# Two chained cross-attention layers with residuals and layer normalisation

A Trainium2 kernel in raw Bass, and a series of changes to it. Each change is traced through the code, then its result is given.

The kernel runs 64 sequences through two cross-attention layers, each with a residual, and normalises the result. Products of query and key weights, and of value and output weights, are formed once in a prologue, and fp32 operands are split into a high and a low f32r part whose three cross products are summed in PSUM. Each engine has its own instruction stream with a prologue, a few unrolled bodies, a `Fori` of thirteen trips with four bodies each, and a tail; a body works on several sequences at different stages. `E0` and the first layer's result in `R` are transposed in 32×32 blocks on the vector engine and reassembled through the DRAM buffers `E0_dram` and `y_dram`. Every cross-engine order is a counting semaphore, and `Seq.count` and `Seq.landed` turn a sequence number into the value to wait for.

## The inputs

The reference program's inputs, by name, type and shape:

~~~text
x: float32 [64, 256, 512]
ctx_512: float32 [64, 256, 256]
L0_xattn_Wq: float32 [512, 512]
L0_xattn_bq: float32 [512]
L0_xattn_Wk: float32 [256, 512]
L0_xattn_bk: float32 [512]
L0_xattn_Wv: float32 [256, 512]
L0_xattn_bv: float32 [512]
L0_xattn_Wo: float32 [512, 512]
L0_xattn_bo: float32 [512]
L1_xattn_Wq: float32 [512, 512]
L1_xattn_bq: float32 [512]
L1_xattn_Wk: float32 [256, 512]
L1_xattn_bk: float32 [512]
L1_xattn_Wv: float32 [256, 512]
L1_xattn_bv: float32 [512]
L1_xattn_gamma: float32 [512]
L1_xattn_beta: float32 [512]
~~~

## The kernel

This version passes the check below.

~~~python
import concourse.bass as bass
from concourse import mybir
from contextlib import ExitStack
P = 128
NSEQ, S, D, L = 64, 256, 512, 256
H = 512
DT, LT, HT, ST = D // P, L // P, H // P, S // P
XW, CW = DT * S, LT * S
SCALE = float(H) ** -0.5
EPS = 1e-6
LOOP_FROM, LOOP_TRIPS = 4, 13
NB = P // 32
class Seq:
    def __init__(self, k, base=None):
        self.k, self.base = k, base
    def plus(self, d):
        return Seq(self.k + d, self.base)
    def there(self):
        return self.base is not None or 0 <= self.k < NSEQ
    def count(self, each=1, of=0, back=0):
        c = each * (self.k - back) + of + 1
        return c if self.base is None else 4 * each * self.base + c
    def landed(self, buffers, back=0):
        c = 16 * ((self.k - back) // buffers + 1)
        return c if self.base is None else 16 * (4 // buffers) * self.base + c
    def index(self):
        return self.k if self.base is None else 4 * self.base + self.k
def build(nc, x, packed, WqT0, bq0, WkT0, WvT0, bv0, Wo0, bo0, WqT1, WkT1, bk1, Wv1, bv1, gamma, beta, out):
    f32, f32r = mybir.dt.float32, mybir.dt.float32r
    ALU, ACT, AX = mybir.AluOpType, mybir.ActivationFunctionType, mybir.AxisListType
    x_v = x.rearrange("n (p q) d -> n p (q d)", q=ST)
    o_v = out.rearrange("n (p q) d -> n p (q d)", q=ST)
    with ExitStack() as stack:
        def sb(name, shape, dt=f32, where=stack):
            return where.enter_context(nc.sbuf_tensor(name, shape, dt))
        def split(name, shape):
            return [sb(name + "_hi", shape, f32r), sb(name + "_lo", shape, f32r)]
        def sem(name):
            return stack.enter_context(nc.semaphore(name))
        ident = sb("ident", [P, P])
        A0 = split("A0", [P, DT, L])
        Bv = split("Bv", [P, LT, D])
        A1 = split("A1", [P, DT, L])
        V1 = split("V1", [P, LT, D])
        pick = sb("pick", [P, P], f32r)
        bvK = sb("bvK", [P, D], f32r)
        row = sb("row", [P, D])
        row_hi = sb("row_hi", [P, D], f32r)
        less = sb("less", [P, 1])
        c0 = sb("c0", [P, LT])
        gamma_b = sb("gamma_b", [P, D])
        beta_b = sb("beta_b", [P, D])
        bcol = sb("bcol", [P, 3, HT])
        half = sb("half", [P, ST])
        WqT0_s = sb("WqT0_s", [P, HT, D])
        WkT0_s = sb("WkT0_s", [P, HT, L])
        WkT1_s = sb("WkT1_s", [P, HT, L])
        Wv1_s = sb("Wv1_s", [P, LT, D])
        with ExitStack() as early:
            WqT1_s = sb("WqT1_s", [P, HT, D], where=early)
            WvT0_s = sb("WvT0_s", [P, HT, L], where=early)
            Wo0_s = sb("Wo0_s", [P, HT, D], where=early)
        Y = [sb(f"Y{n}", [P, ST, D]) for n in range(2)]
        w = split("w", [P, ST, S])
        wcT = split("wcT", [P, LT, S])
        junk = [sb(f"junk{n}", [P, D]) for n in range(ST)]
        IN = [sb(f"IN{n}", [P, XW + 2 * CW]) for n in range(2)]
        xT = split("xT", [P, DT, S])
        cTs = [split(f"cT{n}", [P, LT, S]) for n in range(4)]
        Cs = [split(f"C{n}", [P, ST, L]) for n in range(4)]
        R = [sb(f"R{n}", [P, ST, D]) for n in range(4)]
        uT = split("uT", [P, LT, S])
        vT = split("vT", [P, LT, S])
        PcT = split("PcT", [P, LT, S])
        E0 = sb("E0", [P, ST, S])
        E0_blk = sb("E0_blk", [P, NB, ST * LT, 32])
        PT_raw = sb("PT_raw", [P, NB * ST, LT, 32])
        PT = split("PT", [P, ST * LT, P])
        y_blk = sb("y_blk", [P, NB, ST * DT, 32])
        yT_raw = sb("yT_raw", [P, NB * ST, DT, 32])
        yT = split("yT", [P, ST * DT, P])
        gcol = [sb(f"gcol{n}", [P, ST]) for n in range(2)]
        gT = sb("gT", [P, 1, S])
        w_los = sb("w_los", [P, S], f32r)
        srow = sb("srow", [P, S], f32r)
        nmax0, Z0 = sb("nmax0", [P, ST]), sb("Z0", [P, ST])
        rz0 = [sb(f"rz0{n}", [P, ST]) for n in range(2)]
        nmax1, Z1, rz1 = sb("nmax1", [P, ST]), sb("Z1", [P, ST]), sb("rz1", [P, ST])
        stats = sb("stats", [P, ST, 6])
        mv = sb("mv", [P, ST, 2])
        ve, nmu, rstd, nmr = (sb(n, [P, ST]) for n in ("ve", "nmu", "rstd", "nmr"))
        E0_dram = nc.dram_tensor("E0_dram", (NB, 32, NB, ST * LT * 32), f32, kind="Internal").ap()
        y_dram = nc.dram_tensor("y_dram", (NB, 32, NB, ST * DT * 32), f32, kind="Internal").ap()
        bank = [stack.enter_context(nc.psum_tensor(f"bank{n}", [P, 512], f32)) for n in range(8)]
        g_bank = s_bank = bank[0]
        Pc_bank = v_bank = bank[1]
        u_bank = bank[2]
        g1_b = bank[3]
        S0_bank = wc_bank = bank[4]
        S1_bank = bank[5]
        out_bank = pred_bank = bank[6:8]
        w_in = [sem(f"w_in{n}") for n in range(7)]
        b_in, const_set, pick_set = sem("b_in"), sem("const_set"), sem("pick_set")
        su_full, su_hi, su_lo = sem("su_full"), sem("su_hi"), sem("su_lo")
        in_in = [sem(f"in_in{n}") for n in range(2)]
        x_in = [sem(f"x_in{n}") for n in range(4)]
        y_out = [sem(f"y_out{n}") for n in range(2)]
        xT_hi, xT_lo, cT_hi, cT_lo = sem("xT_hi"), sem("xT_lo"), sem("cT_hi"), sem("cT_lo")
        C_hi, C_lo = sem("C_hi"), sem("C_lo")
        u_full, u_hi, u_lo = sem("u_full"), sem("u_hi"), sem("u_lo")
        S0_full, nmax0_set, E0_set, rz0_set = sem("S0_full"), sem("nmax0_set"), sem("E0_set"), sem("rz0_set")
        E0_blk_set, E0_out, PT_in = sem("E0_blk_set"), sem("E0_out"), sem("PT_in")
        PT_hi, PT_lo = sem("PT_hi"), sem("PT_lo")
        Pc_full, Pc_hi, Pc_lo = sem("Pc_full"), sem("Pc_hi"), sem("Pc_lo")
        out_full, x1_set = sem("out_full"), sem("x1_set")
        g_set, g_full, gT_set = sem("g_set"), sem("g_full"), sem("gT_set")
        y_blk_set, y_blk_out, yT_in = sem("y_blk_set"), sem("y_blk_out"), sem("yT_in")
        yT_hi, yT_lo = sem("yT_hi"), sem("yT_lo")
        v_full, v_hi, v_lo = sem("v_full"), sem("v_hi"), sem("v_lo")
        S1_full, S1_sum, nmax1_set, E1_set = sem("S1_full"), sem("S1_sum"), sem("nmax1_set"), sem("E1_set")
        rz1_set, w_hi, w_lo, w_los_set = sem("rz1_set"), sem("w_hi"), sem("w_lo"), sem("w_los_set")
        s_full, s_hi, s_lo = sem("s_full"), sem("s_hi"), sem("s_lo")
        wc_full, wc_hi, wc_lo = sem("wc_full"), sem("wc_hi"), sem("wc_lo")
        pred_full, x2_set = sem("pred_full"), sem("x2_set")
        stats_set, mv_step, mv_set = sem("stats_set"), sem("mv_step"), sem("mv_set")
        norm_step, norm_set = sem("norm_step"), sem("norm_set")
        Y_set, Y_mul, Y_done = sem("Y_set"), sem("Y_mul"), sem("Y_done")
        def fp(ap):
            return ap.bitcast(f32)
        def flat(t):
            return t[:, :, :].rearrange("p a b -> p (a b)")
        def flat4(t):
            return t[:, :, :, :].rearrange("p a b c -> p (a b c)")
        def by_q(t, k):
            return t[:, :, :].rearrange("p (q k) t -> p q k t", q=ST)[:, :, k, :]
        def raw(t):
            return t[:, :, :, :].rearrange("p (i q) k t -> p i (q k) t", q=ST).rearrange("p i c t -> p c i t")
        def blocks(t):
            return t[:, :, :].rearrange("p c (i t) -> p c i t", i=NB)
        def first(engine, semaphore, value):
            if not isinstance(value, int) or value > 0:
                engine.wait_ge(semaphore, value)
        block = stack.enter_context(nc.Block())
        @block.sync
        def _(sp):
            def weights(dst, src, n):
                sp.dma_start(dst[:, :, :], src).then_inc(w_in[n], 16)
            def load_IN(n):
                if not n.there():
                    return
                first(sp, xT_lo, n.count(back=2))
                first(sp, cT_lo, n.count(back=2))
                first(sp, C_lo, n.count(back=2))
                sp.dma_start(IN[n.k % 2][:, :], packed[n.index()]).then_inc(in_in[n.k % 2], 16)
            def load_x(n):
                if not n.there():
                    return
                first(sp, Y_set, n.count(2, 1, back=4))
                sp.dma_start(flat(R[n.k % 4]), x_v[n.index()]).then_inc(x_in[n.k % 4], 16)
            def move_E0(n):
                if not n.there():
                    return
                sp.wait_ge(E0_blk_set, n.count())
                for i in range(NB):
                    sp.dma_start(E0_dram[:, :, i, :].rearrange("a m x -> m a x"),
                                 E0_blk[32 * i:32 * i + 32, :, :, :].rearrange("p a c t -> p a (c t)")
                                 ).then_inc(E0_out, 16)
                sp.wait_ge(E0_out, n.count(64, 63))
                sp.dma_start(flat4(PT_raw), E0_dram.rearrange("a m i x -> (a m) (i x)")).then_inc(PT_in, 16)
            def move_y(n):
                if not n.there():
                    return
                sp.wait_ge(y_blk_set, n.count())
                for i in range(NB):
                    sp.dma_start(y_dram[:, :, i, :].rearrange("a d x -> d a x"),
                                 y_blk[32 * i:32 * i + 32, :, :, :].rearrange("p a c t -> p a (c t)")
                                 ).then_inc(y_blk_out, 16)
                sp.wait_ge(y_blk_out, n.count(64, 63))
                sp.dma_start(flat4(yT_raw), y_dram.rearrange("a d i x -> (a d) (i x)")).then_inc(yT_in, 16)
            def store(n):
                if not n.there():
                    return
                sp.wait_ge(Y_done, n.count())
                sp.dma_start(o_v[n.index()], flat(Y[n.k % 2])).then_inc(y_out[n.k % 2], 16)
            weights(WqT0_s, WqT0, 0)
            weights(WkT0_s, WkT0, 1)
            load_IN(Seq(0))
            weights(WvT0_s, WvT0, 2)
            weights(Wo0_s, Wo0, 3)
            load_IN(Seq(1))
            weights(WqT1_s, WqT1, 4)
            weights(WkT1_s, WkT1, 5)
            load_x(Seq(0))
            weights(Wv1_s, Wv1, 6)
            load_x(Seq(1))
            load_IN(Seq(2))
            move_E0(Seq(0))
            load_IN(Seq(3))
            move_E0(Seq(1))
            load_IN(Seq(4))
            move_y(Seq(0))
            move_E0(Seq(2))
            move_y(Seq(1))
            def body(r):
                load_IN(r.plus(5))
                load_x(r.plus(2))
                store(r.plus(-2))
                move_E0(r.plus(3))
                move_y(r.plus(2))
            for r in range(0, LOOP_FROM):
                body(Seq(r))
            with sp.Fori(0, LOOP_TRIPS) as j:
                for k in range(4):
                    body(Seq(LOOP_FROM + k, j))
            for r in range(LOOP_FROM + 4 * LOOP_TRIPS, NSEQ + 2):
                body(Seq(r))
            sp.wait_ge(y_out[0], 16 * (NSEQ // 2))
            sp.wait_ge(y_out[1], 16 * (NSEQ // 2))
        @block.tensor
        def _(pe):
            def product(dst, stat, mov, k, first=True):
                for t in range(k):
                    for n, (a, b) in enumerate(((0, 0), (0, 1), (1, 0))):
                        last = nc.tensor.matmul(dst, stat(a, t), mov(b, t), start=(first and t == 0 and n == 0),
                                                stop=(t == k - 1 and n == 2))
                return last
            def cols(bank, t):
                return bank[:, t * S:(t + 1) * S]
            def u_(n):
                if not n.there():
                    return
                pe.wait_ge(xT_lo, n.count())
                first(pe, u_lo, n.count(2, 1, back=1))
                for l in range(LT):
                    last = product(cols(u_bank, l), lambda a, t: A0[a][:, t, l * P:(l + 1) * P],
                                   lambda b, t: xT[b][:, t, :], DT)
                last.then_inc(u_full, 1)
            def S0_(n):
                if not n.there():
                    return
                pe.wait_ge(u_lo, n.count(2, 1))
                pe.wait_ge(cT_lo, n.count())
                first(pe, E0_set, n.count(back=1))
                first(pe, wc_lo, n.count(back=4))
                for q in range(ST):
                    last = product(cols(S0_bank, q), lambda a, t: uT[a][:, t, q * P:(q + 1) * P],
                                   lambda b, t: cTs[n.k % 4][b][:, t, :], LT)
                last.then_inc(S0_full, 1)
            def Pc_(n):
                if not n.there():
                    return
                pe.wait_ge(PT_lo, n.count())
                pe.wait_ge(C_lo, n.count())
                first(pe, v_lo, n.count(back=2))
                for l in range(LT):
                    last = product(cols(Pc_bank, l), lambda a, t: Cs[n.k % 4][a][:, t, l * P:(l + 1) * P],
                                   lambda b, t: by_q(PT[b], t), ST)
                last.then_inc(Pc_full, 1)
            def out_(n, q):
                if not n.there():
                    return
                if q == 0:
                    pe.wait_ge(Pc_lo, n.count())
                first(pe, x1_set, n.count(2, q, back=1))
                first(pe, x2_set, n.count(2, q, back=3))
                product(out_bank[q][:, :], lambda a, t: PcT[a][:, t, q * P:(q + 1) * P],
                        lambda b, t: Bv[b][:, t, :], LT).then_inc(out_full, 1)
            def v_(n):
                if not n.there():
                    return
                pe.wait_ge(yT_lo, n.count())
                if n.plus(1).there():
                    pe.wait_ge(Pc_lo, n.plus(1).count())
                else:
                    pe.wait_ge(v_lo, n.count(back=1))
                for l in range(LT):
                    last = product(cols(v_bank, l), lambda a, t: A1[a][:, t, l * P:(l + 1) * P],
                                   lambda b, t: by_q(yT[b], t), DT)
                last.then_inc(v_full, 1)
            def g_(n):
                if not n.there():
                    return
                pe.wait_ge(g_set, n.count(2, 1))
                first(pe, s_lo, n.count(back=1))
                for q in range(ST):
                    last = nc.tensor.transpose(g_bank[:, q * P:(q + 1) * P],
                                               gcol[n.k % 2][:, q:q + 1].to_broadcast([P, P]), ident[:, :])
                last.then_inc(g_full, 1)
            def S1_(n):
                if not n.there():
                    return
                pe.wait_ge(v_lo, n.count())
                first(pe, w_lo, n.count(back=1))
                for m in range(ST):
                    last = product(cols(S1_bank, m), lambda a, t: cTs[n.k % 4][a][:, t, m * P:(m + 1) * P],
                                   lambda b, t: vT[b][:, t, :], LT)
                last.then_inc(S1_full, 1)
            def s_(n):
                if not n.there():
                    return
                pe.wait_ge(w_los_set, n.count())
                pe.wait_ge(gT_set, n.count())
                for t, part in enumerate((w[0][:, 0, :], w[0][:, 1, :], w_los[:, :])):
                    last = nc.tensor.matmul(s_bank[:, 0:S], pick[:, :], part, start=(t == 0), stop=(t == 2))
                last.then_inc(s_full, 1)
            def wc_(n):
                if not n.there():
                    return
                if n.plus(3).there():
                    pe.wait_ge(E0_set, n.plus(3).count())
                else:
                    pe.wait_ge(wc_lo, n.count(back=1))
                for l in range(LT):
                    last = product(cols(wc_bank, l), lambda a, t: Cs[n.k % 4][a][:, t, l * P:(l + 1) * P],
                                   lambda b, t: w[b][:, t, :], ST)
                last.then_inc(wc_full, 1)
            def pred_(n, q):
                if not n.there():
                    return
                if q == 0:
                    pe.wait_ge(s_lo, n.count())
                    pe.wait_ge(wc_lo, n.count())
                if n.plus(2).there():
                    pe.wait_ge(x1_set, n.plus(2).count(2, q))
                else:
                    pe.wait_ge(x2_set, n.count(2, q, back=1))
                dst = pred_bank[q][:, :]
                nc.tensor.matmul(dst, srow[:, q * P:(q + 1) * P], bvK[:, :], start=True, stop=False)
                product(dst, lambda a, t: wcT[a][:, t, q * P:(q + 1) * P], lambda b, t: V1[b][:, t, :], LT,
                        first=False).then_inc(pred_full, 1)
            def A_half(dst, WqT, WkT, n):
                for k in (0, 1):
                    d = 2 * n + k
                    for h in range(HT):
                        last = nc.tensor.matmul(dst[:, k * L:(k + 1) * L], WqT[:, h, d * P:(d + 1) * P],
                                                WkT[:, h, :], start=(h == 0), stop=(h == HT - 1))
                last.then_inc(su_full, 1)
            def over_h(dst, stat, mov):
                for h in range(HT):
                    last = nc.tensor.matmul(dst, stat(h), mov[:, h, :], start=(h == 0), stop=(h == HT - 1))
                last.then_inc(su_full, 1)
            def wide(n):
                return lambda h: bcol[:, n, h:h + 1].to_broadcast([P, P])
            pe.wait_ge(w_in[0], 16)
            pe.wait_ge(w_in[1], 16)
            A_half(bank[6], WqT0_s, WkT0_s, 0)
            A_half(bank[7], WqT0_s, WkT0_s, 1)
            pe.wait_ge(b_in, 16 * 7)
            for l in range(LT):
                for h in range(HT):
                    last = nc.tensor.matmul(bank[0][:, l:l + 1], WkT0_s[:, h, l * P:(l + 1) * P],
                                            bcol[:, 0, h:h + 1], start=(h == 0), stop=(h == HT - 1))
            last.then_inc(su_full, 1)
            pe.wait_ge(su_lo, 2)
            u_(Seq(0))
            pe.wait_ge(w_in[2], 16)
            pe.wait_ge(w_in[3], 16)
            over_h(bank[5][:, :], lambda h: WvT0_s[:, h, 0:P], Wo0_s)
            over_h(bank[3][:, :], lambda h: WvT0_s[:, h, P:2 * P], Wo0_s)
            S0_(Seq(0))
            u_(Seq(1))
            pe.wait_ge(w_in[4], 16)
            pe.wait_ge(w_in[5], 16)
            A_half(bank[6], WqT1_s, WkT1_s, 0)
            S0_(Seq(1))
            A_half(bank[7], WqT1_s, WkT1_s, 1)
            pe.wait_ge(su_lo, 5)
            over_h(bank[3][:, :], wide(2), WqT1_s)
            Pc_(Seq(0))
            u_(Seq(2))
            pe.wait_ge(su_lo, 7)
            out_(Seq(0), 0)
            out_(Seq(0), 1)
            Pc_(Seq(1))
            S0_(Seq(2))
            out_(Seq(1), 0)
            out_(Seq(1), 1)
            u_(Seq(3))
            over_h(bank[5][:, :], wide(1), Wo0_s)
            v_(Seq(0))
            pe.wait_ge(const_set, 2)
            pe.wait_ge(pick_set, 2)
            pe.wait_ge(su_lo, 11)
            def body(r, u=True):
                if u:
                    u_(r.plus(3))
                Pc_(r.plus(2))
                g_(r)
                S1_(r)
                S0_(r.plus(3))
                pred_(r.plus(-1), 0)
                pred_(r.plus(-1), 1)
                out_(r.plus(2), 0)
                out_(r.plus(2), 1)
                v_(r.plus(1))
                s_(r)
                wc_(r)
            body(Seq(0), u=False)
            for r in range(1, LOOP_FROM):
                body(Seq(r))
            with pe.Fori(0, LOOP_TRIPS) as j:
                for k in range(4):
                    body(Seq(LOOP_FROM + k, j))
            for r in range(LOOP_FROM + 4 * LOOP_TRIPS, NSEQ + 1):
                body(Seq(r))
        @block.scalar
        def _(act):
            def copy(dst, src, **kw):
                return nc.scalar.activation(dst, src, ACT.Copy, **kw)
            for n, v in enumerate((bq0, bv0, bk1)):
                act.dma_start(bcol[:, n, :], v.rearrange("(p t) -> p t", p=P)).then_inc(b_in, 16)
            for dst, v in ((row[0:96, :], bv1), (row[96:P, :], bo0), (gamma_b[:, :], gamma), (beta_b[:, :], beta)):
                act.dma_start(dst, v.rearrange("(a n) -> a n", a=1).to_broadcast([dst.shape[0], D])
                              ).then_inc(b_in, 16)
            def xT_h(n):
                if not n.there():
                    return
                act.wait_ge(in_in[n.k % 2], n.landed(2))
                first(act, u_full, n.count(back=1))
                copy(flat(xT[0]), IN[n.k % 2][:, 0:XW]).then_inc(xT_hi, 1)
            def cT_h(n):
                if not n.there():
                    return
                act.wait_ge(in_in[n.k % 2], n.landed(2))
                first(act, S1_full, n.count(back=4))
                copy(flat(cTs[n.k % 4][0]), IN[n.k % 2][:, XW:XW + CW]).then_inc(cT_hi, 1)
            def C_h(n):
                if not n.there():
                    return
                act.wait_ge(in_in[n.k % 2], n.landed(2))
                first(act, wc_full, n.count(back=4))
                copy(flat(Cs[n.k % 4][0]), IN[n.k % 2][:, XW + CW:XW + 2 * CW]).then_inc(C_hi, 1)
            def u_h(n):
                if not n.there():
                    return
                act.wait_ge(u_full, n.count())
                first(act, S0_full, n.count(back=1))
                for l in range(LT):
                    nc.scalar.activation(uT[0][:, l, :], u_bank[:, l * S:(l + 1) * S], ACT.Identity,
                                         bias=c0[:, l:l + 1]).then_inc(u_hi, 1)
            def exps0(n):
                if not n.there():
                    return
                act.wait_ge(nmax0_set, n.count())
                for q in range(ST):
                    last = nc.scalar.activation(E0[:, q, :], S0_bank[:, q * S:(q + 1) * S], ACT.Exp,
                                                bias=nmax0[:, q:q + 1], accum_out=Z0[:, q:q + 1])
                last.then_inc(E0_set, 1)
            def PT_h(n):
                if not n.there():
                    return
                act.wait_ge(PT_in, n.count(16, 15))
                first(act, Pc_full, n.count(back=1))
                copy(blocks(PT[0]), raw(PT_raw)).then_inc(PT_hi, 1)
            def Pc_h(n):
                if not n.there():
                    return
                act.wait_ge(Pc_full, n.count())
                first(act, out_full, n.count(2, 1, back=1))
                copy(flat(PcT[0]), Pc_bank[:, :]).then_inc(Pc_hi, 1)
            def yT_h(n):
                if not n.there():
                    return
                act.wait_ge(yT_in, n.count(16, 15))
                first(act, v_full, n.count(back=1))
                copy(blocks(yT[0]), raw(yT_raw)).then_inc(yT_hi, 1)
            def v_h(n):
                if not n.there():
                    return
                act.wait_ge(v_full, n.count())
                first(act, S1_full, n.count(back=1))
                copy(flat(vT[0]), v_bank[:, :]).then_inc(v_hi, 1)
            def gT_(n):
                if not n.there():
                    return
                act.wait_ge(g_full, n.count())
                first(act, S1_sum, n.count(back=1))
                copy(gT[:, 0, :], g_bank[:, 0:S]).then_inc(gT_set, 1)
            def exps1(n):
                if not n.there():
                    return
                act.wait_ge(nmax1_set, n.count())
                for m in range(ST):
                    E1 = S1_bank[:, m * S:(m + 1) * S]
                    last = nc.scalar.activation(E1, E1, ACT.Exp, bias=nmax1[:, m:m + 1],
                                                accum_out=Z1[:, m:m + 1])
                last.then_inc(E1_set, 1)
            def w_h(n):
                if not n.there():
                    return
                act.wait_ge(rz1_set, n.count())
                first(act, wc_full, n.count(back=1))
                for m in range(ST):
                    last = copy(w[0][:, m, :], S1_bank[:, m * S:(m + 1) * S], scale=rz1[:, m:m + 1])
                last.then_inc(w_hi, 1)
            def s_h(n):
                if not n.there():
                    return
                act.wait_ge(s_full, n.count())
                first(act, pred_full, n.count(2, 1, back=1))
                copy(srow[0:96, :], s_bank[0:96, 0:S]).then_inc(s_hi, 1)
            def wc_h(n):
                if not n.there():
                    return
                act.wait_ge(wc_full, n.count())
                first(act, pred_full, n.count(2, 1, back=1))
                copy(flat(wcT[0]), wc_bank[:, :]).then_inc(wc_hi, 1)
            def normalise(n):
                if not n.there():
                    return
                act.wait_ge(norm_set, n.count())
                first(act, y_out[n.k % 2], n.landed(2, back=2))
                for q in range(ST):
                    nc.scalar.activation(Y[n.k % 2][:, q, :], R[n.k % 4][:, q, :], ACT.Identity,
                                         bias=nmr[:, q:q + 1], scale=rstd[:, q:q + 1]).then_inc(Y_set, 1)
            def half_hi(dst, n, src, full):
                act.wait_ge(su_full, full)
                copy(dst[:, 2 * n:2 * n + 2, :].rearrange("p a b -> p (a b)"), src[:, :], scale=SCALE
                     ).then_inc(su_hi, 1)
            def Bv_hi(l, src, full):
                act.wait_ge(su_full, full)
                copy(Bv[0][:, l, :], src[:, :]).then_inc(su_hi, 1)
            xT_h(Seq(0))
            cT_h(Seq(0))
            half_hi(A0[0], 0, bank[6], 1)
            half_hi(A0[0], 1, bank[7], 2)
            C_h(Seq(0))
            act.wait_ge(su_lo, 3)
            u_h(Seq(0))
            xT_h(Seq(1))
            Bv_hi(0, bank[5], 4)
            Bv_hi(1, bank[3], 5)
            cT_h(Seq(1))
            exps0(Seq(0))
            C_h(Seq(1))
            u_h(Seq(1))
            xT_h(Seq(2))
            half_hi(A1[0], 0, bank[6], 6)
            exps0(Seq(1))
            half_hi(A1[0], 1, bank[7], 7)
            act.wait_ge(w_in[6], 16)
            copy(flat(V1[0]), flat(Wv1_s)).then_inc(su_hi, 1)
            PT_h(Seq(0))
            cT_h(Seq(2))
            C_h(Seq(2))
            Pc_h(Seq(0))
            u_h(Seq(2))
            xT_h(Seq(3))
            PT_h(Seq(1))
            cT_h(Seq(3))
            Pc_h(Seq(1))
            exps0(Seq(2))
            C_h(Seq(3))
            u_h(Seq(3))
            yT_h(Seq(0))
            act.wait_ge(su_lo, 10)
            copy(row_hi[:, :], row[:, :]).then_inc(su_hi, 1)
            PT_h(Seq(2))
            v_h(Seq(0))
            def body(r, prefix=True):
                if prefix:
                    wc_h(r.plus(-1))
                    C_h(r.plus(3))
                    u_h(r.plus(3))
                Pc_h(r.plus(2))
                gT_(r)
                yT_h(r.plus(1))
                cT_h(r.plus(4))
                xT_h(r.plus(4))
                exps0(r.plus(3))
                exps1(r)
                w_h(r)
                normalise(r.plus(-1))
                v_h(r.plus(1))
                s_h(r)
                PT_h(r.plus(3))
            body(Seq(0), prefix=False)
            for r in range(1, LOOP_FROM):
                body(Seq(r))
            with act.Fori(0, LOOP_TRIPS) as j:
                for k in range(4):
                    body(Seq(LOOP_FROM + k, j))
            for r in range(LOOP_FROM + 4 * LOOP_TRIPS, NSEQ + 1):
                body(Seq(r))
        @block.vector
        def _(dve):
            def minus(dst, src, hi):
                return nc.vector.tensor_tensor(dst, src, fp(hi), ALU.subtract)
            def u_l(n):
                if not n.there():
                    return
                dve.wait_ge(u_hi, n.count(2, 1))
                for l in range(LT):
                    nc.vector.scalar_tensor_tensor(uT[1][:, l, :], u_bank[:, l * S:(l + 1) * S], c0[:, l:l + 1],
                                                   fp(uT[0][:, l, :]), ALU.add, ALU.subtract).then_inc(u_lo, 1)
            def max0(n):
                if not n.there():
                    return
                dve.wait_ge(S0_full, n.count())
                nc.vector.tensor_reduce(nmax0[:, :], S0_bank[:, :].rearrange("p (a b) -> p a b", a=ST), AX.X,
                                        ALU.max, negate=True).then_inc(nmax0_set, 1)
            def E0_blocks(n):
                if not n.there():
                    return
                dve.wait_ge(E0_set, n.count())
                first(dve, PT_lo, n.count(back=1))
                nc.vector.transpose(E0_blk[:, :, :, :].rearrange("p a c t -> p c a t"),
                                    flat(E0).rearrange("p (c a t) -> p c a t", a=NB, t=32)
                                    ).then_inc(E0_blk_set, 1)
                first(dve, x1_set, n.count(2, 1, back=2))
                nc.vector.reciprocal(rz0[n.k % 2][:, :], Z0[:, :]).then_inc(rz0_set, 1)
            def Pc_l(n):
                if not n.there():
                    return
                dve.wait_ge(Pc_hi, n.count())
                minus(flat(PcT[1]), Pc_bank[:, :], flat(PcT[0])).then_inc(Pc_lo, 1)
            def x1(n, q):
                if not n.there():
                    return
                if q == 0:
                    dve.wait_ge(x_in[n.k % 4], n.landed(4))
                    dve.wait_ge(rz0_set, n.count())
                dve.wait_ge(out_full, n.count(2, q))
                nc.vector.scalar_tensor_tensor(R[n.k % 4][:, q, :], out_bank[q][:, :], rz0[n.k % 2][:, q:q + 1],
                                               R[n.k % 4][:, q, :], ALU.mult, ALU.add).then_inc(x1_set, 1)
            def y_blocks(n):
                if not n.there():
                    return
                dve.wait_ge(x1_set, n.count(2, 1))
                first(dve, yT_lo, n.count(back=1))
                nc.vector.transpose(y_blk[:, :, :, :].rearrange("p a c t -> p c a t"),
                                    flat(R[n.k % 4]).rearrange("p (c a t) -> p c a t", a=NB, t=32)
                                    ).then_inc(y_blk_set, 1)
            def dot(n, q):
                if not n.there():
                    return
                dve.wait_ge(x1_set, n.count(2, 1))
                first(dve, g_set, n.count(2, q, back=1))
                first(dve, g_full, n.count(back=2))
                nc.vector.scalar_tensor_tensor(junk[q][:, :], R[n.k % 4][:, q, :], 1.0, g1_b[:, :], ALU.mult,
                                               ALU.mult, accum_out=gcol[n.k % 2][:, q:q + 1]).then_inc(g_set, 1)
            def v_l(n):
                if not n.there():
                    return
                dve.wait_ge(v_hi, n.count())
                minus(flat(vT[1]), v_bank[:, :], flat(vT[0])).then_inc(v_lo, 1)
            def max1(n):
                if not n.there():
                    return
                dve.wait_ge(gT_set, n.count())
                dve.wait_ge(S1_full, n.count())
                E1 = S1_bank[:, :].rearrange("p (a b) -> p a b", a=ST)
                nc.vector.tensor_tensor(E1, E1, gT[:, :, :].to_broadcast([P, ST, S]), ALU.add
                                        ).then_inc(S1_sum, 1)
                dve.wait_ge(S1_sum, n.count())
                nc.vector.tensor_reduce(nmax1[:, :], E1, AX.X, ALU.max, negate=True).then_inc(nmax1_set, 1)
            def rz1_(n):
                if not n.there():
                    return
                dve.wait_ge(E1_set, n.count())
                nc.vector.reciprocal(rz1[:, :], Z1[:, :]).then_inc(rz1_set, 1)
            def w_l(n):
                if not n.there():
                    return
                dve.wait_ge(w_hi, n.count())
                for m in range(ST):
                    last = nc.vector.scalar_tensor_tensor(w[1][:, m, :], S1_bank[:, m * S:(m + 1) * S],
                                                          rz1[:, m:m + 1], fp(w[0][:, m, :]),
                                                          ALU.mult, ALU.subtract)
                last.then_inc(w_lo, 1)
            def w_low_sum(n):
                if not n.there():
                    return
                dve.wait_ge(w_lo, n.count())
                first(dve, s_full, n.count(back=1))
                nc.vector.tensor_tensor(w_los[:, :], fp(w[1][:, 0, :]), fp(w[1][:, 1, :]), ALU.add
                                        ).then_inc(w_los_set, 1)
            def s_l(n):
                if not n.there():
                    return
                dve.wait_ge(s_hi, n.count())
                minus(srow[32:33, :], s_bank[32:33, 0:S], srow[32:33, :]).then_inc(s_lo, 1)
            def wc_l(n):
                if not n.there():
                    return
                dve.wait_ge(wc_hi, n.count())
                minus(flat(wcT[1]), wc_bank[:, :], flat(wcT[0])).then_inc(wc_lo, 1)
            def x2(n, q):
                if not n.there():
                    return
                dve.wait_ge(pred_full, n.count(2, q))
                nc.vector.tensor_tensor(R[n.k % 4][:, q, :], pred_bank[q][:, :], R[n.k % 4][:, q, :], ALU.add
                                        ).then_inc(x2_set, 1)
            def moments(n):
                if not n.there():
                    return
                for q in range(ST):
                    dve.wait_ge(x2_set, n.count(2, q))
                    nc.vector.bn_stats(stats[:, q, :], R[n.k % 4][:, q, :]).then_inc(stats_set, 1)
            def stats_ready(n):
                if n.there():
                    dve.wait_ge(stats_set, n.count(2, 1))
            def variances(n):
                if not n.there():
                    return
                for q in range(ST):
                    last = nc.vector.bn_aggr(mv[:, q, :], stats[:, q, :])
                last.then_inc(mv_step, 1)
                dve.wait_ge(mv_step, n.count())
                first(dve, norm_set, n.count(back=1))
                nc.vector.tensor_scalar(ve[:, :], mv[:, :, 1], EPS, None, ALU.add)
                nc.vector.tensor_scalar(nmu[:, :], mv[:, :, 0], -1.0, None, ALU.mult).then_inc(mv_set, 1)
            def half_lo(dst, hi, n, src, step):
                dve.wait_ge(su_hi, step)
                nc.vector.scalar_tensor_tensor(dst[:, 2 * n:2 * n + 2, :].rearrange("p a b -> p (a b)"),
                                               src[:, :], SCALE,
                                               fp(hi[:, 2 * n:2 * n + 2, :].rearrange("p a b -> p (a b)")),
                                               ALU.mult, ALU.subtract).then_inc(su_lo, 1)
            def Bv_lo(l, src, step):
                dve.wait_ge(su_hi, step)
                minus(Bv[1][:, l, :], src[:, :], Bv[0][:, l, :]).then_inc(su_lo, 1)
            nc.vector.memset(half[:, :], -0.5)
            nc.vector.memset(fp(pick[:, :]), 0.0)
            nc.vector.memset(fp(srow[96:P, :]), 0.0).then_inc(pick_set, 1)
            dve.wait_ge(pick_set, 1)
            for c in (0, 32, 64):
                nc.vector.memset(fp(pick[:, c:c + 1]), 1.0)
            nc.vector.memset(fp(srow[96:98, :]), 1.0).then_inc(pick_set, 1)
            half_lo(A0[1], A0[0], 0, bank[6], 1)
            half_lo(A0[1], A0[0], 1, bank[7], 2)
            dve.wait_ge(su_full, 3)
            nc.vector.tensor_scalar(c0[:, :], bank[0][:, 0:LT], SCALE, None, ALU.mult).then_inc(su_lo, 1)
            dve.wait_ge(su_lo, 3)
            u_l(Seq(0))
            Bv_lo(0, bank[5], 3)
            Bv_lo(1, bank[3], 4)
            max0(Seq(0))
            E0_blocks(Seq(0))
            u_l(Seq(1))
            half_lo(A1[1], A1[0], 0, bank[6], 5)
            max0(Seq(1))
            E0_blocks(Seq(1))
            half_lo(A1[1], A1[0], 1, bank[7], 6)
            dve.wait_ge(su_hi, 7)
            minus(flat(V1[1]), flat(Wv1_s), flat(V1[0])).then_inc(su_lo, 1)
            dve.wait_ge(su_full, 8)
            nc.vector.tensor_scalar(g1_b[:, :], g1_b[:, :], SCALE, None, ALU.mult).then_inc(su_lo, 1)
            Pc_l(Seq(0))
            u_l(Seq(2))
            x1(Seq(0), 0)
            x1(Seq(0), 1)
            y_blocks(Seq(0))
            Pc_l(Seq(1))
            max0(Seq(2))
            E0_blocks(Seq(2))
            x1(Seq(1), 0)
            x1(Seq(1), 1)
            y_blocks(Seq(1))
            u_l(Seq(3))
            dve.wait_ge(su_lo, 9)
            dve.wait_ge(su_full, 9)
            dve.wait_ge(b_in, 16 * 7)
            nc.vector.tensor_tensor(row[96:P, :], bank[5][96:P, :], row[96:P, :], ALU.add).then_inc(su_lo, 1)
            dve.wait_ge(su_hi, 8)
            dve.wait_ge(const_set, 5)
            nc.vector.scalar_tensor_tensor(bvK[:, :], fp(row_hi[:, :]), less[:, 0:1], row[:, :], ALU.mult, ALU.add
                                           ).then_inc(su_lo, 1)
            dot(Seq(0), 0)
            dot(Seq(0), 1)
            v_l(Seq(0))
            def body(r, u=True):
                s_l(r.plus(-1))
                wc_l(r.plus(-1))
                dot(r.plus(1), 0)
                dot(r.plus(1), 1)
                if u:
                    u_l(r.plus(3))
                Pc_l(r.plus(2))
                max1(r)
                max0(r.plus(3))
                x2(r.plus(-1), 0)
                E0_blocks(r.plus(3))
                x2(r.plus(-1), 1)
                rz1_(r)
                moments(r.plus(-1))
                stats_ready(r.plus(-1))
                w_l(r)
                variances(r.plus(-1))
                w_low_sum(r)
                x1(r.plus(2), 0)
                x1(r.plus(2), 1)
                y_blocks(r.plus(2))
                v_l(r.plus(1))
            body(Seq(0), u=False)
            for r in range(1, LOOP_FROM):
                body(Seq(r))
            with dve.Fori(0, LOOP_TRIPS) as j:
                for k in range(4):
                    body(Seq(LOOP_FROM + k, j))
            for r in range(LOOP_FROM + 4 * LOOP_TRIPS, NSEQ + 1):
                body(Seq(r))
        @block.gpsimd
        def _(pool):
            def minus(dst, src, hi):
                return nc.gpsimd.tensor_tensor(dst, src, fp(hi), ALU.subtract)
            def xT_l(n):
                if not n.there():
                    return
                pool.wait_ge(xT_hi, n.count())
                minus(flat(xT[1]), IN[n.k % 2][:, 0:XW], flat(xT[0])).then_inc(xT_lo, 1)
            def cT_l(n):
                if not n.there():
                    return
                pool.wait_ge(cT_hi, n.count())
                minus(flat(cTs[n.k % 4][1]), IN[n.k % 2][:, XW:XW + CW], flat(cTs[n.k % 4][0])).then_inc(cT_lo, 1)
            def C_l(n):
                if not n.there():
                    return
                pool.wait_ge(C_hi, n.count())
                minus(flat(Cs[n.k % 4][1]), IN[n.k % 2][:, XW + CW:XW + 2 * CW], flat(Cs[n.k % 4][0])
                      ).then_inc(C_lo, 1)
            def PT_l(n):
                if not n.there():
                    return
                pool.wait_ge(PT_hi, n.count())
                minus(blocks(PT[1]), raw(PT_raw), blocks(PT[0])).then_inc(PT_lo, 1)
            def yT_l(n):
                if not n.there():
                    return
                pool.wait_ge(yT_hi, n.count())
                minus(blocks(yT[1]), raw(yT_raw), blocks(yT[0])).then_inc(yT_lo, 1)
            def scales(n):
                if not n.there():
                    return
                pool.wait_ge(mv_set, n.count())
                first(pool, Y_set, n.count(2, 1, back=1))
                nc.gpsimd.tensor_tensor(rstd[:, :], ve[:, :], half[:, :], ALU.pow).then_inc(norm_step, 1)
                pool.wait_ge(norm_step, n.count())
                nc.gpsimd.tensor_tensor(nmr[:, :], nmu[:, :], rstd[:, :], ALU.mult).then_inc(norm_set, 1)
            def finish(n):
                if not n.there():
                    return
                y = Y[n.k % 2]
                for q in range(ST):
                    pool.wait_ge(Y_set, n.count(2, q))
                    nc.gpsimd.tensor_tensor(y[:, q, :], y[:, q, :], gamma_b[:, :], ALU.mult).then_inc(Y_mul, 1)
                for q in range(ST):
                    pool.wait_ge(Y_mul, n.count(2, q))
                    last = nc.gpsimd.tensor_tensor(y[:, q, :], y[:, q, :], beta_b[:, :], ALU.add)
                last.then_inc(Y_done, 1)
            nc.gpsimd.memset(ident[:, :], 0.0).then_inc(const_set, 1)
            pool.wait_ge(const_set, 1)
            nc.gpsimd.affine_select(out=ident[:, :], in_=ident[:, :], compare_op=ALU.not_equal, fill=1.0,
                                    base=0, pattern=[[-1, P]], channel_multiplier=1).then_inc(const_set, 1)
            nc.gpsimd.memset(less[:, :], 0.0).then_inc(const_set, 1)
            for n, p in enumerate((64, 97)):
                pool.wait_ge(const_set, 3 + n)
                nc.gpsimd.affine_select(out=less[:, :], in_=less[:, :], compare_op=ALU.not_equal, fill=-1.0,
                                        base=-p, pattern=[[0, 1]], channel_multiplier=1).then_inc(const_set, 1)
            xT_l(Seq(0))
            cT_l(Seq(0))
            C_l(Seq(0))
            xT_l(Seq(1))
            cT_l(Seq(1))
            C_l(Seq(1))
            xT_l(Seq(2))
            PT_l(Seq(0))
            cT_l(Seq(2))
            C_l(Seq(2))
            xT_l(Seq(3))
            PT_l(Seq(1))
            cT_l(Seq(3))
            C_l(Seq(3))
            yT_l(Seq(0))
            PT_l(Seq(2))
            pool.wait_ge(b_in, 16 * 7)
            def body(r, prefix=True):
                if prefix:
                    PT_l(r.plus(2))
                    C_l(r.plus(3))
                finish(r.plus(-2))
                yT_l(r.plus(1))
                xT_l(r.plus(4))
                cT_l(r.plus(4))
                scales(r.plus(-1))
            body(Seq(0), prefix=False)
            for r in range(1, LOOP_FROM):
                body(Seq(r))
            with pool.Fori(0, LOOP_TRIPS) as j:
                for k in range(4):
                    body(Seq(LOOP_FROM + k, j))
            for r in range(LOOP_FROM + 4 * LOOP_TRIPS, NSEQ + 2):
                body(Seq(r))
def kernel(**inputs):
    import numpy as _np
    import concourse.bacc as _bacc
    from concourse import mybir as _mybir
    from concourse.bass_utils import run_bass_kernel_spmd as _run
    a = {k: _np.asarray(v) for k, v in inputs.items()}
    x, c = a["x"], a["ctx_512"]
    xT = x.reshape(NSEQ, P, ST, DT, P).transpose(0, 4, 3, 2, 1).reshape(NSEQ, P, XW)
    cT = c.reshape(NSEQ, P, ST, LT, P).transpose(0, 4, 3, 2, 1).reshape(NSEQ, P, CW)
    arrays = {
        "x": x,
        "packed": _np.concatenate([xT, cT, c.reshape(NSEQ, P, CW)], axis=2),
        "WqT0": a["L0_xattn_Wq"].T.reshape(P, HT, D),
        "bq0": a["L0_xattn_bq"],
        "WkT0": a["L0_xattn_Wk"].T.reshape(P, HT, L),
        "WvT0": a["L0_xattn_Wv"].T.reshape(P, HT, L),
        "bv0": a["L0_xattn_bv"],
        "Wo0": a["L0_xattn_Wo"].reshape(P, HT, D),
        "bo0": a["L0_xattn_bo"],
        "WqT1": a["L1_xattn_Wq"].T.reshape(P, HT, D),
        "WkT1": a["L1_xattn_Wk"].T.reshape(P, HT, L),
        "bk1": a["L1_xattn_bk"],
        "Wv1": a["L1_xattn_Wv"].reshape(LT, P, D).transpose(1, 0, 2),
        "bv1": a["L1_xattn_bv"],
        "gamma": a["L1_xattn_gamma"],
        "beta": a["L1_xattn_beta"],
    }
    arrays = {f"in_{k}": _np.ascontiguousarray(v) for k, v in arrays.items()}
    nc = _bacc.Bacc("TRN2", target_bir_lowering=False, num_devices=1)
    args = [nc.dram_tensor(k, v.shape, _mybir.dt.from_np(v.dtype), kind="ExternalInput").ap()
            for k, v in arrays.items()]
    args.append(nc.dram_tensor("out", (NSEQ, S, D), _mybir.dt.float32, kind="ExternalOutput").ap())
    build(nc, *args)
    r = _run(nc, [arrays], core_ids=[0])
    return r.results[0]["out"]
~~~

## The check

Each version is built for the chip and then run in the instruction-level simulator with its race detector on. The run must end, and the outputs must be finite and agree with the reference within bounds. A version can fail by a data race (a PSUM bank conflict among them), a semaphore race, a deadlock, NaN or inf, wrong values, a read of memory that it has not written, or a refusal by the build. The simulator fills memory that was never written with NaN and refuses most reads of bytes that still belong to an earlier tile.

## Change 1, to the kernel above

~~~diff
--- before.py
+++ after.py
@@ -75,13 +75,12 @@
         E0 = sb("E0", [P, ST, S])
         E0_blk = sb("E0_blk", [P, NB, ST * LT, 32])
         PT_raw = sb("PT_raw", [P, NB * ST, LT, 32])
-        PT = split("PT", [P, ST * LT, P])
+        PT = split("PT", [P, NB * ST, LT, 32])
         y_blk = sb("y_blk", [P, NB, ST * DT, 32])
         yT_raw = sb("yT_raw", [P, NB * ST, DT, 32])
-        yT = split("yT", [P, ST * DT, P])
+        yT = split("yT", [P, NB * ST, DT, 32])
         gcol = [sb(f"gcol{n}", [P, ST]) for n in range(2)]
         gT = sb("gT", [P, 1, S])
-        w_los = sb("w_los", [P, S], f32r)
         srow = sb("srow", [P, S], f32r)
         nmax0, Z0 = sb("nmax0", [P, ST]), sb("Z0", [P, ST])
         rz0 = [sb(f"rz0{n}", [P, ST]) for n in range(2)]
@@ -118,7 +117,7 @@
         yT_hi, yT_lo = sem("yT_hi"), sem("yT_lo")
         v_full, v_hi, v_lo = sem("v_full"), sem("v_hi"), sem("v_lo")
         S1_full, S1_sum, nmax1_set, E1_set = sem("S1_full"), sem("S1_sum"), sem("nmax1_set"), sem("E1_set")
-        rz1_set, w_hi, w_lo, w_los_set = sem("rz1_set"), sem("w_hi"), sem("w_lo"), sem("w_los_set")
+        rz1_set, w_hi, w_lo = sem("rz1_set"), sem("w_hi"), sem("w_lo")
         s_full, s_hi, s_lo = sem("s_full"), sem("s_hi"), sem("s_lo")
         wc_full, wc_hi, wc_lo = sem("wc_full"), sem("wc_hi"), sem("wc_lo")
         pred_full, x2_set = sem("pred_full"), sem("x2_set")
@@ -132,11 +131,7 @@
         def flat4(t):
             return t[:, :, :, :].rearrange("p a b c -> p (a b c)")
         def by_q(t, k):
-            return t[:, :, :].rearrange("p (q k) t -> p q k t", q=ST)[:, :, k, :]
-        def raw(t):
-            return t[:, :, :, :].rearrange("p (i q) k t -> p i (q k) t", q=ST).rearrange("p i c t -> p c i t")
-        def blocks(t):
-            return t[:, :, :].rearrange("p c (i t) -> p c i t", i=NB)
+            return t[:, :, k, :].rearrange("p (i q) t -> p q i t", q=ST)
         def first(engine, semaphore, value):
             if not isinstance(value, int) or value > 0:
                 engine.wait_ge(semaphore, value)
@@ -298,10 +293,12 @@
             def s_(n):
                 if not n.there():
                     return
-                pe.wait_ge(w_los_set, n.count())
+                pe.wait_ge(w_lo, n.count())
                 pe.wait_ge(gT_set, n.count())
-                for t, part in enumerate((w[0][:, 0, :], w[0][:, 1, :], w_los[:, :])):
-                    last = nc.tensor.matmul(s_bank[:, 0:S], pick[:, :], part, start=(t == 0), stop=(t == 2))
+                for t in range(ST):
+                    for b in range(2):
+                        last = nc.tensor.matmul(s_bank[:, 0:S], pick[:, :], w[b][:, t, :],
+                                                start=(t == 0 and b == 0), stop=(t == ST - 1 and b == 1))
                 last.then_inc(s_full, 1)
             def wc_(n):
                 if not n.there():
@@ -451,7 +448,7 @@
                     return
                 act.wait_ge(PT_in, n.count(16, 15))
                 first(act, Pc_full, n.count(back=1))
-                copy(blocks(PT[0]), raw(PT_raw)).then_inc(PT_hi, 1)
+                copy(flat4(PT[0]), flat4(PT_raw)).then_inc(PT_hi, 1)
             def Pc_h(n):
                 if not n.there():
                     return
@@ -463,7 +460,7 @@
                     return
                 act.wait_ge(yT_in, n.count(16, 15))
                 first(act, v_full, n.count(back=1))
-                copy(blocks(yT[0]), raw(yT_raw)).then_inc(yT_hi, 1)
+                copy(flat4(yT[0]), flat4(yT_raw)).then_inc(yT_hi, 1)
             def v_h(n):
                 if not n.there():
                     return
@@ -668,13 +665,6 @@
                                                           rz1[:, m:m + 1], fp(w[0][:, m, :]),
                                                           ALU.mult, ALU.subtract)
                 last.then_inc(w_lo, 1)
-            def w_low_sum(n):
-                if not n.there():
-                    return
-                dve.wait_ge(w_lo, n.count())
-                first(dve, s_full, n.count(back=1))
-                nc.vector.tensor_tensor(w_los[:, :], fp(w[1][:, 0, :]), fp(w[1][:, 1, :]), ALU.add
-                                        ).then_inc(w_los_set, 1)
             def s_l(n):
                 if not n.there():
                     return
@@ -786,7 +776,6 @@
                 stats_ready(r.plus(-1))
                 w_l(r)
                 variances(r.plus(-1))
-                w_low_sum(r)
                 x1(r.plus(2), 0)
                 x1(r.plus(2), 1)
                 y_blocks(r.plus(2))
@@ -823,12 +812,12 @@
                 if not n.there():
                     return
                 pool.wait_ge(PT_hi, n.count())
-                minus(blocks(PT[1]), raw(PT_raw), blocks(PT[0])).then_inc(PT_lo, 1)
+                minus(flat4(PT[1]), flat4(PT_raw), flat4(PT[0])).then_inc(PT_lo, 1)
             def yT_l(n):
                 if not n.there():
                     return
                 pool.wait_ge(yT_hi, n.count())
-                minus(blocks(yT[1]), raw(yT_raw), blocks(yT[0])).then_inc(yT_lo, 1)
+                minus(flat4(yT[1]), flat4(yT_raw), flat4(yT[0])).then_inc(yT_lo, 1)
             def scales(n):
                 if not n.there():
                     return
~~~

It keeps PT and yT in the block order of PT_raw and yT_raw, reorders columns in by_q, and replaces w_los with two further matmuls in s_ reading w directly. Two things are to be checked: whether by_q gives Pc_ and v_ the same columns in the same order as before, and whether w_h and w_l rewrite w only after s_ and wc_ have read it.

`raw` and `blocks` stored `PT_raw[p, i*2+q, k, t]` at `PT[p, q*2+k, i*32+t]`, and the old `by_q` gave it as column q*128 + i*32 + t for a fixed k. Now `copy(flat4(PT[0]), flat4(PT_raw))` keeps the index (i*2+q, k, t), and `rearrange("p (i q) t -> p q i t", q=ST)` walks q, then four i, then 32 t. The 256 columns keep their order. For `yT` only k differs, running over four values.

`s_` of sequence n waits for `w_lo` at n+1, which the last instruction of `w_l` sets after waiting on `w_hi`, so both parts exist. Its four matmuls add the high and low parts of both slices, with one start and one stop.

`wc_` follows `s_` in the tensor body. The Trainium skill's page "TensorE: Matmul & The Clock Gate" states that matmuls complete in program order, so `wc_full` at n+1 covers both readers. `w_h` of n+1 waits for that value before rewriting `w[0]`, and `w_l` of n+1 waits for the `w_hi` that follows.

Verdict: it passes the check.

Result: the version passed the check.

## Change 2, on top of change 1

~~~diff
--- before.py
+++ after.py
@@ -63,7 +63,6 @@
         Y = [sb(f"Y{n}", [P, ST, D]) for n in range(2)]
         w = split("w", [P, ST, S])
         wcT = split("wcT", [P, LT, S])
-        junk = [sb(f"junk{n}", [P, D]) for n in range(ST)]
         IN = [sb(f"IN{n}", [P, XW + 2 * CW]) for n in range(2)]
         xT = split("xT", [P, DT, S])
         cTs = [split(f"cT{n}", [P, LT, S]) for n in range(4)]
@@ -79,6 +78,7 @@
         y_blk = sb("y_blk", [P, NB, ST * DT, 32])
         yT_raw = sb("yT_raw", [P, NB * ST, DT, 32])
         yT = split("yT", [P, NB * ST, DT, 32])
+        junk = [sb(f"junk{n}", [P, D]) for n in range(ST)]
         gcol = [sb(f"gcol{n}", [P, ST]) for n in range(2)]
         gT = sb("gT", [P, 1, S])
         srow = sb("srow", [P, S], f32r)
@@ -152,25 +152,35 @@
                     return
                 first(sp, Y_set, n.count(2, 1, back=4))
                 sp.dma_start(flat(R[n.k % 4]), x_v[n.index()]).then_inc(x_in[n.k % 4], 16)
+            def held(value):
+                return value if isinstance(value, int) else sp.snap(value)
             def move_E0(n):
                 if not n.there():
                     return
-                sp.wait_ge(E0_blk_set, n.count())
+                made, out, taken = held(n.count()), held(n.count(64, 63)), held(n.count(back=1))
+                landed = held(n.count(16, 15, back=1))
+                sp.wait_ge(E0_blk_set, made)
+                first(sp, PT_in, landed)
                 for i in range(NB):
                     sp.dma_start(E0_dram[:, :, i, :].rearrange("a m x -> m a x"),
                                  E0_blk[32 * i:32 * i + 32, :, :, :].rearrange("p a c t -> p a (c t)")
                                  ).then_inc(E0_out, 16)
-                sp.wait_ge(E0_out, n.count(64, 63))
+                sp.wait_ge(E0_out, out)
+                first(sp, PT_lo, taken)
                 sp.dma_start(flat4(PT_raw), E0_dram.rearrange("a m i x -> (a m) (i x)")).then_inc(PT_in, 16)
             def move_y(n):
                 if not n.there():
                     return
-                sp.wait_ge(y_blk_set, n.count())
+                made, out, taken = held(n.count()), held(n.count(64, 63)), held(n.count(back=1))
+                landed = held(n.count(16, 15, back=1))
+                sp.wait_ge(y_blk_set, made)
+                first(sp, yT_in, landed)
                 for i in range(NB):
                     sp.dma_start(y_dram[:, :, i, :].rearrange("a d x -> d a x"),
                                  y_blk[32 * i:32 * i + 32, :, :, :].rearrange("p a c t -> p a (c t)")
                                  ).then_inc(y_blk_out, 16)
-                sp.wait_ge(y_blk_out, n.count(64, 63))
+                sp.wait_ge(y_blk_out, out)
+                first(sp, yT_lo, taken)
                 sp.dma_start(flat4(yT_raw), y_dram.rearrange("a d i x -> (a d) (i x)")).then_inc(yT_in, 16)
             def store(n):
                 if not n.there():
@@ -586,8 +596,8 @@
             def u_l(n):
                 if not n.there():
                     return
-                dve.wait_ge(u_hi, n.count(2, 1))
                 for l in range(LT):
+                    dve.wait_ge(u_hi, n.count(2, l))
                     nc.vector.scalar_tensor_tensor(uT[1][:, l, :], u_bank[:, l * S:(l + 1) * S], c0[:, l:l + 1],
                                                    fp(uT[0][:, l, :]), ALU.add, ALU.subtract).then_inc(u_lo, 1)
             def max0(n):
@@ -600,7 +610,7 @@
                 if not n.there():
                     return
                 dve.wait_ge(E0_set, n.count())
-                first(dve, PT_lo, n.count(back=1))
+                first(dve, E0_out, n.count(64, 63, back=1))
                 nc.vector.transpose(E0_blk[:, :, :, :].rearrange("p a c t -> p c a t"),
                                     flat(E0).rearrange("p (c a t) -> p c a t", a=NB, t=32)
                                     ).then_inc(E0_blk_set, 1)
@@ -624,7 +634,7 @@
                 if not n.there():
                     return
                 dve.wait_ge(x1_set, n.count(2, 1))
-                first(dve, yT_lo, n.count(back=1))
+                first(dve, y_blk_out, n.count(64, 63, back=1))
                 nc.vector.transpose(y_blk[:, :, :, :].rearrange("p a c t -> p c a t"),
                                     flat(R[n.k % 4]).rearrange("p (c a t) -> p c a t", a=NB, t=32)
                                     ).then_inc(y_blk_set, 1)
@@ -748,6 +758,8 @@
             y_blocks(Seq(1))
             u_l(Seq(3))
             dve.wait_ge(su_lo, 9)
+            dot(Seq(0), 0)
+            dot(Seq(0), 1)
             dve.wait_ge(su_full, 9)
             dve.wait_ge(b_in, 16 * 7)
             nc.vector.tensor_tensor(row[96:P, :], bank[5][96:P, :], row[96:P, :], ALU.add).then_inc(su_lo, 1)
@@ -755,8 +767,6 @@
             dve.wait_ge(const_set, 5)
             nc.vector.scalar_tensor_tensor(bvK[:, :], fp(row_hi[:, :]), less[:, 0:1], row[:, :], ALU.mult, ALU.add
                                            ).then_inc(su_lo, 1)
-            dot(Seq(0), 0)
-            dot(Seq(0), 1)
             v_l(Seq(0))
             def body(r, u=True):
                 s_l(r.plus(-1))
~~~

It moves junk later in SBUF, waits on snapped values and more semaphores in move_E0 and move_y, relaxes the E0_blk, y_blk and u_l waits, and runs dot(Seq(0), q) earlier. Two things are to be checked: whether buffers reusing the space of WqT1_s, WvT0_s and Wo0_s are written only after those weights' last use, and whether PT_raw and yT_raw are refilled only after both split halves are made.

`WqT1_s`, `WvT0_s` and `Wo0_s` take 8192, 4096 and 8192 bytes a partition, and the declarations after the `early` stack refill that space in order. `Y` takes 8192, `w` 4096 and `wcT` 4096, which reaches the middle of `Wo0_s`. With `junk` moved down, `IN` is next: the 1024-word x part of `IN[0]` lies on rows 2 and 3 of `Wo0_s`.

The sync queue issues `load_IN(Seq(0))` and then `weights(Wo0_s, Wo0, 3)`. For sequence 0 `count(back=2)` is -1, so `first` emits no wait, and `weights` has none. The Trainium skill's page "DMA: Bandwidth & Descriptors" states that sharing a queue does not order two DMAs' writes. Both write the same bytes: a data race.

`PT_raw` and `yT_raw` are sound: `taken` is n, so `PT_lo` and `yT_lo` show both parts of sequence n-1 made. The `u_l` wait is a second fault, since both engines then read `u_bank` together; it lies behind `xT_h`, which needs `IN[0]` landed, so the loads are met first.

Verdict: it fails with a data race.

Result: the version failed with a data race.

~~~text
RaceCondition: Single-core race (core 0)
WRITE(Wo0_s) without proper synchronization with prior op WRITE(IN0) that updates in_in0 to 16, but this WRITE only waited on in_in0 >= 0. Both are SDMA packets (numbered per (queue, engine) ring, over the whole run, in the order their producers registered them): prior is packets on HWDGE queue of SP (qSPDynamicHW) engines 0,1,2,3,4,5,6,7,8,9,10,11,12,13,14,15 (#2 on engine 0); current is packets on HWDGE queue of SP (qSPDynamicHW) engines 0,1,2,3,4,5,6,7,8,9,10,11,12,13,14,15 (#4 on engine 0): same ring (engine 0), but no packet from #2 up to (not including) #4 carries DMB or WB, and a bit on [cut]
[cut]
~~~

## Change 3, to the kernel above

~~~diff
--- before.py
+++ after.py
@@ -298,10 +298,12 @@
             def s_(n):
                 if not n.there():
                     return
-                pe.wait_ge(w_los_set, n.count())
+                pe.wait_ge(w_lo, n.count())
                 pe.wait_ge(gT_set, n.count())
-                for t, part in enumerate((w[0][:, 0, :], w[0][:, 1, :], w_los[:, :])):
-                    last = nc.tensor.matmul(s_bank[:, 0:S], pick[:, :], part, start=(t == 0), stop=(t == 2))
+                for t in range(ST):
+                    for b in range(2):
+                        last = nc.tensor.matmul(s_bank[:, 0:S], pick[:, :], w[b][:, t, :],
+                                                start=(t == 0 and b == 0), stop=(t == ST - 1 and b == 1))
                 last.then_inc(s_full, 1)
             def wc_(n):
                 if not n.there():
~~~

It makes s_ wait on w_lo and sum the four slices of w by matmul, while w_low_sum still writes w_los and increments w_los_set. Two things are to be checked: whether each w_low_sum is ordered before the next sequence's w_l and w_low_sum rewrite w[1] and w_los, and whether s_ has finished reading w before w_h and w_l rewrite it.

`w_low_sum` of sequence n reads `w[1]` and writes `w_los` on the vector engine, which also runs `w_l` of n+1. Between the two, the next body has `x2`, `moments` and `stats_ready` for n. The last waits for `stats_set` at 2n+2, the completion of two `bn_stats` queued behind `w_low_sum`. The vector queue is strict FIFO, so that read and that write are over before `w_l` of n+1 issues, and `w_low_sum` of n+1 comes later still.

`s_` waits for `w_lo` at n+1, set by the last instruction of `w_l`, which had waited on `w_hi`. Its four matmuls therefore read finished parts, and `w_low_sum` beside them reads `w[1]` without writing it.

`wc_` follows `s_` in the tensor body, matmuls complete in program order, and `wc_full` sits on the last matmul of `wc_`. `w_h` of n+1 waits with `first(act, wc_full, n.count(back=1))` for n+1 before it rewrites `w[0]`. `w_l` of n+1 waits for the `w_hi` that follows, so `w[1]` is rewritten after both readers too.

Verdict: it passes the check.

Result: the version passed the check.
